# A change to a kernel

A Trainium2 kernel in raw Bass. Each change is traced through the code before it is run; then its result is given, and at the end why.

## The inputs

The reference program's inputs, by name, type and shape:

~~~text
x: float32 [6250, 128]
src: int32 [106250]
dst: int32 [106250]
edge_attr_20: float32 [106250, 20]
edge_weight: float32 [106250]
L0_gnn_W: float32 [128, 128]
L0_gnn_b: float32 [128]
L0_gnn_gamma: float32 [128]
L0_gnn_beta: float32 [128]
L1_gnn_W_in2f: float32 [128, 128]
L1_gnn_W_f1: float32 [128, 20]
L1_gnn_b_f1: float32 [128]
L1_gnn_W_f2: float32 [128, 128]
L1_gnn_b_f2: float32 [128]
L1_gnn_W_o1: float32 [128, 128]
L1_gnn_b_o1: float32 [128]
L1_gnn_W_o2: float32 [128, 128]
L1_gnn_b_o2: float32 [128]
L2_gnn_theta_w: float32 [4, 128, 128]
L2_gnn_theta_b: float32 [4, 128]
L2_gnn_phi_w: float32 [4, 128, 128]
L2_gnn_phi_b: float32 [4, 128]
L3_gnn_W1: float32 [128, 128]
L3_gnn_b1: float32 [128]
L3_gnn_W2: float32 [128, 128]
L3_gnn_b2: float32 [128]
~~~

## The kernel

This version passes the check below. Parts that the changes do not touch are left out, as marked.

~~~python
import concourse.bass as bass
from concourse import mybir
from contextlib import ExitStack
P = 128
N = 6250
E = 106250
F = 128
K_ATTR = 20
NT = -(-N // P)
N_PAD = NT * P
GROUP = 7
SIZES = [6] * 7 + [5, 2]
STARTS = [sum(SIZES[:g]) for g in range(len(SIZES))]
NG = len(SIZES)
GN = GROUP * P
UNROLL = 32
HALF = 16
T = -(-E // (P * UNROLL)) * UNROLL
ITERS = T // UNROLL
# ... lines 20 to 26 stand in the diff
TB = -(-T // P)
BLOCK = 32
BLOCKS = T // BLOCK
BIG = 1.0e38
EPS = 1e-5
ALPHA = 0.01
SMU_S = 2.0 ** 0.5 * 2.5 * (1 - ALPHA)
SMU_G = (1 - ALPHA) / SMU_S
ROW_SUM = E_PAD
ROW_MAX = E_PAD + 1
# ... lines 37 to 42 stand in the diff
def gnn_kernel(nc, x, src, dst, edge_attr, edge_weight, w0, b0, gamma, beta, w_in2f, w_f1, b_f1,
               w_f2, b_f2, w_o1, b_o1, w_o2, b_o2, theta_w, theta_b, phi_w, phi_b, w1, b1, w2, b2, out):
    f32, i32, u32, bf16 = mybir.dt.float32, mybir.dt.int32, mybir.dt.uint32, mybir.dt.bfloat16
    ALU = mybir.AluOpType
    ACT = mybir.ActivationFunctionType
    ds = bass.ds
    ctx = ExitStack()
    with ctx:
        def sb(name, shape, dt=f32):
            return ctx.enter_context(nc.sbuf_tensor(name, shape, dt))
# ... lines 53 to 55 left out
        def sem(name, phase=True):
            s = ctx.enter_context(nc.semaphore(name))
            if phase:
                cleared.append(s)
            return s
        def wait(eng, s, value):
            if not isinstance(value, int) or value > 0:
                eng.wait_ge(s, value)
        def hold(eng, s, value):
            if not isinstance(value, int) or value > 0:
                eng.wait_ge(s, value)
                if not isinstance(value, int):
                    eng.sem_inc(held[eng.engine], 1)
        table = dram("table", (N_PAD, F))
# ... lines 70 to 79 left out
        BASE = sb("BASE", [P, NT, F])
# ... lines 81 to 84 left out
        SRCF = sb("SRCF", [P, T])
        SCAT = sb("SCAT", [P, T])
        ident = sb("ident", [P, P])
        ones = sb("ones", [P, P])
        ones_bf = sb("ones_bf", [2, P], bf16)
        lower = sb("lower", [P, P])
        iota_p = sb("iota_p", [P, 1])
        iota_bf = sb("iota_bf", [P, P], bf16)
        iota_i = sb("iota_i", [P, P], i32)
        iota_pi = sb("iota_pi", [P, 1], i32)
        zeros = sb("zeros", [P, HALF * F])
# ... lines 96 to 102 stand in the diff
            v = WORK[:, k * (T + 8):k * (T + 8) + T + 1]
            return v if dt == f32 else v.bitcast(dt)
        SRC, DP, LOI, HII = (field(k, i32) for k in range(4))
        SRC_LO, SRC_HI, DSTF = (field(k) for k in range(4, 7))
        LOB, HIB = field(7, bf16), field(8, bf16)
        deg = sb("deg", [P, NT])
        last_pad = sb("last_pad", [P, NT + 1])
        dinv = sb("dinv", [P, NT])
        tmpn = sb("tmpn", [P, 8, NT])
        idx_sum = sb("idx_sum", [P, NT], i32)
        idx_max = sb("idx_max", [P, NT], i32)
        idx_first = sb("idx_first", [P, NT], i32)
        seg = sb("seg", [P, 4])
        idx_patch = sb("idx_patch", [P, 1], i32)
        first_dst = sb("first_dst", [P, 1], i32)
        cont_cols = sb("cont_cols", [P, 2, P])
        CONT = sb("CONT", [P, P])
        CHAIN = sb("CHAIN", [P, P])
# ... lines 121 to 128 stand in the diff
        FE = sb("FE", [P, 2, GROUP, F])
        FT = sb("FT", [P, 2, GN])
        raw = NR[:, :, :, :].rearrange("p a b f -> p (a b) f")
        stats = sb("stats", [P, 2 * NG, 6])
        mv = sb("mv", [P, 2, GROUP, 2])
        norm = sb("norm", [P, 2, 3, GROUP])
        bnp = sb("bnp", [P, 8])
        WT = sb("WT", [P, 2, F])
        WO1 = sb("WO1", [P, F])
        WO2G = sb("WO2G", [P, F])
# ... lines 139 to 141 left out
        WE = sb("WE", [P, LAYERS, 2 * F])
# ... lines 143 to 153 left out
        AT = sb("AT", [P, 2, CQ, KA])
# ... lines 155 to 160 left out
        SROW = sb("SROW", [2, 2, HALF * P], bf16)
        banks = [ctx.enter_context(nc.psum_tensor(f"bank{i}", [P, 1024], f32)) for i in range(4)]
        def gsl(g, first=0, n=None):
            a = STARTS[g] + first
            return slice(a, a + (SIZES[g] if n is None else n))
        def group_rows(ap, g):
            return ap[gsl(g).start * P:gsl(g).stop * P, :].rearrange("(t p) f -> p t f", p=P)
        def bank(i, n=1):
            return banks[i // 2][:, i % 2 * 512:(i % 2 + n) * 512]
        loads_s, loads_a, consts = sem("loads_s"), sem("loads_a"), sem("consts")
        order_v, order_p, order_a = sem("order_v"), sem("order_p"), sem("order_a")
        pe_done, cp_done = sem("pe_done"), sem("cp_done")
        blocks_ready, blocks_out = sem("blocks_ready"), sem("blocks_out")
        hot, counted = sem("hot"), sem("counted")
# ... lines 175 to 181 stand in the diff
        attr_in = [sem(f"attr_in{i}") for i in range(2)]
        acc_in = [sem(f"acc_in{i}") for i in range(2)]
        spread, compared = sem("spread"), sem("compared")
        attr_turned, attr_sb = sem("attr_turned"), sem("attr_sb")
        hidden, gelu_done, filtered = sem("hidden"), sem("gelu_done"), sem("filtered")
        expanded, messaged = sem("expanded"), sem("messaged")
        summed, totalled = sem("summed"), sem("totalled")
        held = {e.engine: sem(f"held_{n}") for n, e in (("sp", nc.sync), ("pool", nc.gpsimd))}
        based, bn_ready, bn_root, bn_done = sem("based"), sem("bn_ready"), sem("bn_root"), sem("bn_done")
        rows_used, var_ready, std_ready = sem("rows_used"), sem("var_ready"), sem("std_ready")
        norm_ready, feat_ready = sem("norm_ready"), sem("feat_ready")
        turned, turned_sb = sem("turned"), sem("turned_sb")
# ... lines 194 to 200 stand in the diff
        x_in = sem("x_in", phase=False)
        added = [sem(f"added{k}", phase=False) for k in range(ACCS)]
        class Total:
            gathers = 0
            rows = [0, 0]
            patches = 0
        total = Total()
        def clear():
            with nc.Block() as block:
                @block.sync
# ... lines 211 to 221 left out
        class Steps:
# ... lines 223 to 227 left out
            def join(self):
                wait(self.eng, self.s, self.n)
            def then(self, ins):
                self.did(ins)
                self.join()
        with nc.Block() as block:
            @block.gpsimd
            def _(pool):
# ... lines 236 to 241 left out
                st.did(pool.iota(iota_pi[:], [[1, 1]], base=0, channel_multiplier=1))
                st.did(pool.iota(iota_i[:], [[1, P]], base=0, channel_multiplier=0))
                st.join()
                pool.affine_select(out=ident[:], in_=ones[:], compare_op=ALU.is_equal, fill=0.0,
                                   base=0, pattern=[[-1, P]], channel_multiplier=1)
                pool.affine_select(out=lower[:], in_=ones[:], compare_op=ALU.is_ge, fill=0.0,
                                   base=0, pattern=[[-1, P]], channel_multiplier=1)
                pool.affine_select(out=upper[:], in_=ones[:], compare_op=ALU.is_ge, fill=0.0,
                                   base=0, pattern=[[1, P]], channel_multiplier=-1)
            @block.vector
            def _(dve):
# ... lines 253 to 256 left out
                dve.memset(ones_bf[:], 1.0)
# ... lines 258 to 300 left out
        with nc.Block() as block:
            @block.tensor
            def _(pe):
                for k in range(NW):
                    wait(pe, cp_done, k - 3)
                    nc.tensor.transpose(bank(k % 4)[:, 0:F], raw[:, k, :], ident[:]).then_inc(pe_done, 1)
# ... lines 307 to 309 left out
                for l in range(LAYERS):
                    for k, first in ((4 + l, True), (4 + LAYERS + l, False)):
                        m = nc.tensor.matmul(bank(5)[:, l * F:(l + 1) * F], ones[0:1, :], rowb[:, k, :],
                                             start=first, stop=not first)
                m.then_inc(pe_done, 1)
                pe.wait_ge(order_p, 1)
                pe.wait_ge(cp_done, NW)
                for j in range(QUAD):
                    nc.tensor.transpose(bank(j)[0:KA, 0:F], WB[:, j, :], ident[:])
# ... lines 319 to 322 left out
                m.then_inc(pe_done, 1)
            @block.scalar
            def _(act):
                for k in range(NW):
                    act.wait_ge(pe_done, k + 1)
                    p = bank(k % 4)[:, 0:F]
                    if k < 2:
                        last = act.copy(WT[:, k, :], p)
                    elif k in (2, 4):
                        g, lin = (WF2G, WF2L) if k == 2 else (WO2G, WO2L)
                        act.activation(g[:], p, ACT.Copy, scale=SMU_G)
                        last = act.activation(lin[:], p, ACT.Copy, scale=ALPHA)
                    elif k == 3:
                        last = act.copy(WO1[:], p)
                    else:
                        which, l = divmod(k - 5, LAYERS)
                        last = act.copy(WE[:, l, 0:F] if which == 0 else BASE[:, l, :], p)
                    last.then_inc(cp_done, 1)
                act.wait_ge(pe_done, NW + 1)
                act.copy(bias_o2[:], bank(4)[:, 0:F])
                act.copy(bias_g[:, :, :].rearrange("p a b -> p (a b)"), bank(4)[:, F:3 * F])
                act.copy(bias_e[:, :, :].rearrange("p a b -> p (a b)"), bank(5))
                act.wait_ge(pe_done, NW + 2)
                for j in range(QUAD):
                    act.copy(W1Q[:, j, :], bank(j)[0:KA, 0:F])
                    act.copy(W21Q[:, j, :], bank(4 + j)[0:KA, 0:F] if j > 1 else bank(j)[0:KA, F:2 * F])
                act.activation(cols[:, 5:6], cols[:, 4:5], ACT.Copy, scale=SMU_S)
            @block.gpsimd
            def _(pool):
# ... lines 352 to 356 left out
                pool.affine_select(out=G[:, 0, :], in_=ones[:], compare_op=ALU.is_equal, fill=0.0,
                                   base=1, pattern=[[-1, P]], channel_multiplier=1)
                pool.affine_select(out=G[:, 1, :], in_=ones[:], compare_op=ALU.is_ge, fill=0.0,
                                   base=1 - P, pattern=[[-1, P]], channel_multiplier=1)
            @block.vector
            def _(dve):
# ... lines 363 to 366 left out
                st.did(dve.tensor_copy(SRCF[:], SRC[:, 0:T]))
# ... lines 368 to 385 left out
                st.did(dve.tensor_tensor(SRC_HI[:, 0:T], SRCF[:], SRC_LO[:, 0:T], ALU.subtract))
# ... lines 387 to 394 left out
        OL = WORK[:, 0:BLOCKS * P // 2].bitcast(bf16)
        ohl = OL.rearrange("p (t n) -> p t n", t=BLOCKS)
        OH = WORK[:, BLOCKS * P // 2:BLOCKS * (P + NT + 1) // 2].bitcast(bf16)
        ohh = OH.rearrange("p (t n) -> p t n", t=BLOCKS)[:, :, 0:NT]
        first_free = BLOCKS * (P + NT + 1) // 2
        SRC_T = WORK[:, first_free:first_free + TB * P].bitcast(bf16)
        assert first_free + TB * P <= 4 * (T + 8)
        srct = SRC_T[:, 0:2 * TB * P].rearrange("t (k b p) -> t k b p", k=2, b=TB)
        BLK = NR[:, :, :, :].rearrange("p a b f -> p (a b f)")[:, 0:NT * BLOCK]\
# ... lines 404 to 407 left out
        def table_row(ap, column):
            return bass.IndirectOffsetOnAxis(column.bitcast(u32), 0)
        def node_stats(dve, st, g):
# ... lines 411 to 414 left out
            wait(dve, feat_ready, g - 1)
# ... lines 416 to 419 left out
        def node_scale(dve, st, g):
            s, n = g % 2, SIZES[g]
            dve.wait_ge(std_ready, g + 1)
            st.then(dve.reciprocal(norm[:, s, 1, 0:n], norm[:, s, 0, 0:n]))
            dve.scalar_tensor_tensor(norm[:, s, 2, 0:n], mv[:, s, 0:n, 0], -1.0, norm[:, s, 1, 0:n],
                                     ALU.mult, ALU.mult).then_inc(norm_ready, 1)
        def node_norm(act, g):
# ... lines 427 to 430 left out
            wait(act, turned, g - 1)
            for t in range(n):
                i = act.activation(FE[:, s, t, :], X[:, STARTS[g] + t, :], ACT.Relu,
                                   bias=norm[:, s, 2, t:t + 1], scale=norm[:, s, 1, t:t + 1])
            i.then_inc(feat_ready, 1)
        def turn_features(pe, g, b, source=None):
            for t in range(SIZES[g]):
                m = nc.tensor.transpose(bank(b + t // 4)[:, t % 4 * P:(t % 4 + 1) * P],
                                        FE[:, g % 2, t, :] if source is None else source(t), ident[:])
            return m
        def copy_turned(act, g, b):
            act.wait_ge(turned, g + 1)
            wait(act, projected, g - 1)
# ... lines 444 to 446 left out
        def store_table(sp):
            for g in range(NG):
                sp.wait_ge(table_ready, g + 1)
                sp.dma_start(group_rows(table, g), TBL[:, gsl(g), :]).then_inc(table_out, 16)
        with nc.Block() as block:
            @block.vector
            def _(dve):
                st = Steps(dve, order_v)
                le, tile, upto, last, first, has, root, node = (tmpn[:, k, :] for k in range(8))
# ... lines 456 to 469 left out
                dve.wait_ge(pe_done, 1)
# ... lines 471 to 505 left out
                dve.wait_ge(pe_done, 2)
                st.then(dve.tensor_copy(first, bank(7)[:, 0:NT]))
                dve.tensor_tensor(deg[:], last_pad[:, 1:NT + 1], first, ALU.subtract).then_inc(cp_done, 1)
# ... lines 509 to 522 left out
                st.then(dve.tensor_single_scalar(last, last_pad[:, 1:NT + 1], -1.0, ALU.add))
                for o, row in ((idx_sum, ROW_SUM), (idx_max, ROW_MAX)):
                    st.then(dve.tensor_single_scalar(le, last, -float(row), ALU.add))
                    st.then(dve.tensor_tensor(le, le, has, ALU.mult))
                    st.then(dve.tensor_single_scalar(le, le, float(row), ALU.add))
                    st.then(dve.tensor_copy(o[:], le))
                st.then(dve.tensor_single_scalar(node, node, float(E_PAD), ALU.add))
                st.then(dve.tensor_tensor(le, first, node, ALU.subtract))
                st.then(dve.tensor_tensor(le, le, has, ALU.mult))
                st.then(dve.tensor_tensor(le, le, node, ALU.add))
# ... lines 533 to 538 left out
            def _(pe):
                def first_product(g):
                    pe.wait_ge(feat_ready, g + 1)
                    wait(pe, turned_sb, g)
                    turn_features(pe, g, 2).then_inc(turned, 1)
                    pe.wait_ge(turned_sb, g + 1)
                    wait(pe, evicted, g)
# ... lines 546 to 557 left out
                nc.tensor.matmul(bank(6)[:, 0:P], cont_cols[:, 0, :], ident[:], start=True, stop=True)
                nc.tensor.matmul(bank(6)[:, P:2 * P], cont_cols[:, 1, :], ident[:], start=True,
                                 stop=True).then_inc(pe_done, 1)
                first_product(0)
                for k in range(2 * TB):
                    which, b = divmod(k, TB)
                    w = min(P, T - b * P)
                    wait(pe, src_sb, k)
                    nc.tensor.transpose(bank(1)[0:w, 0:P], (SRC_HI, SRC_LO)[which][:, b * P:b * P + w],
                                        ident[:]).then_inc(src_turned, 1)
# ... lines 568 to 570 left out
                nc.tensor.matmul(bank(7)[:, 0:NT], G[:, 0, :], last_pad[:, 1:NT + 1], start=True, stop=False)
                nc.tensor.matmul(bank(7)[:, 0:NT], G[:, 1, :], last_pad[:, 0:NT], start=False,
                                 stop=True).then_inc(pe_done, 1)
                for g in range(NG):
                    pe.wait_ge(ht_scaled, g + 1)
                    wait(pe, table_ready, g - 1)
# ... lines 577 to 580 left out
            def _(act):
# ... lines 582 to 587 left out
                for g in range(NG):
# ... lines 589 to 594 left out
                    for k in range(2 * TB):
# ... lines 596 to 598 left out
                        act.copy(srct[0:w, which, b, :], bank(1)[0:w, 0:P]).then_inc(src_sb, 1)
# ... lines 600 to 603 left out
                for g in range(NG):
                    h = HT[:, STARTS[g] * P:(STARTS[g] + SIZES[g]) * P]
                    act.activation(h, h, ACT.Identity, bias=bnp[:, 6:7], scale=bnp[:, 4:5])\
# ... lines 607 to 610 left out
            def _(pool):
                pool.wait_ge(blocks_ready, 1)
                pool.wait_ge(blocks_out, 32)
                for k, tiles in enumerate(splits):
                    for t in tiles:
                        pool.indirect_dma_start(BLK[:, t, :], None, dst_blocks,
                                                table_row(dst_blocks, idx_first[:, t:t + 1]))\
                            .then_inc(rows_landed[k], 16)
                    total.rows[k] += 16 * len(tiles)
            @block.sync
            def _(sp):
                n = 0
                def store(o, i):
                    nonlocal n
                    sp.dma_start(o, i).then_inc(loads_s, 16)
                    n += 16
# ... lines 627 to 629 left out
                store(run_rows[ROW_SUM:ROW_SUM + 1, :], zeros[0:1, 0:F])
                store(run_rows[ROW_MAX:ROW_MAX + 1, :], neutral[0:1, :])
                store(attr_pad.rearrange("e k -> (e k)")[0:E * K_ATTR].rearrange("(a b) -> a b", a=50),
                      edge_attr.rearrange("e k -> (e k)").rearrange("(a b) -> a b", a=50))
                store(attr_pad[E:E + P, :], zeros[:, 0:K_ATTR])
                left = E_PAD - E - P
                if left > 0:
                    store(attr_pad[E + P:E_PAD, :], zeros[0:left, 0:K_ATTR])
                for k in range(ACCS):
                    rows = acc_dram[k].rearrange("(p t) f -> p (t f)", p=P)
                    for a, w in pieces((NT + 1) * F, HALF * F):
                        store(rows[:, a:a + w], zeros[:, 0:w])
                sp.wait_ge(src_sb, 2 * TB)
                for k in range(2):
                    rows = src_rows[k, :].rearrange("(t p) -> t p", p=P)
                    full = T // P
                    store(rows[0:full * P, :].rearrange("(b t) p -> t b p", t=P), srct[:, k, 0:full, :])
                    store(rows[full * P:T, :], srct[0:T - full * P, k, full, :])
# ... lines 648 to 651 left out
        def update(block, index, base, post, norm_x, weights, finish, before=None, scatter=False):
# ... lines 653 to 655 left out
            def firsts_out(pool, g):
                if g == 0:
                    for h in range(2):
                        pool.wait_ge(zeroed[h], 16 * ITERS)
                pool.wait_ge(table_ready, g + 1)
                for t in range(SIZES[g]):
                    k = STARTS[g] + t
                    pool.indirect_dma_start(fill_rows, table_row(fill_rows, idx_first[:, k:k + 1]),
                                            TBL[:, k, :], None).then_inc(firsts, 16)
            @block.gpsimd
            def _(pool):
                if "pool" in before:
                    before["pool"](pool)
                if index is not None:
                    for g in range(NG):
                        s = g % 2
                        wait(pool, rows_used, g - 1)
                        for t in range(SIZES[g]):
                            k = STARTS[g] + t
                            pool.indirect_dma_start(NR[:, s, t, :], None, run_rows,
                                                    table_row(run_rows, index[:, k:k + 1]))\
# ... lines 677 to 684 left out
            def _(dve):
# ... lines 686 to 688 left out
                def front(g):
                    s = g % 2
                    if index is not None:
                        dve.wait_ge(rows_landed[s], base[s] + 16 * sum(SIZES[s:g + 1:2]))
                        if not norm_x:
                            wait(dve, turned, g - 1)
# ... lines 695 to 726 left out
            def _(pe):
                if "pe" in before:
                    before["pe"](pe)
                for g in range(NG):
                    pe.wait_ge(feat_ready if norm_x else rows_used, g + 1)
                    wait(pe, turned_sb, g)
                    turn_features(pe, g, 0).then_inc(turned, 1)
                    pe.wait_ge(turned_sb, g + 1)
                    wait(pe, table_ready, g - 1 if len(weights) == 1 else g)
                    if on_v is not None and on_a is not None:
                        wait(pe, based, g)
                    for k, weight in enumerate(weights):
                        for t in range(SIZES[g]):
                            first = 2 + 2 * (k if len(weights) > 1 else g % 2)
                            m = nc.tensor.matmul(bank(first + t // 4)[:, t % 4 * F:(t % 4 + 1) * F],
                                                 FT[:, g % 2, t * P:(t + 1) * P], weight,
                                                 start=True, stop=True)
                    m.then_inc(projected, 1)
            @block.sync
            def _(sp):
                if "sp" in before:
                    before["sp"](sp)
# ... lines 749 to 776 stand in the diff
                pool.indirect_dma_start(run_rows, table_row(run_rows, idx_patch[:]), patch[:, 1, :], None)\
                    .then_inc(patched, 16)
# ... lines 779 to 807 stand in the diff
                                                     bank(q % 2)[:, j % QUAD * P:(j % QUAD + 1) * P],
# ... lines 809 to 815 stand in the diff
                st.then(dve.tensor_tensor(carry_t[:, 0, 1:P], bank(0)[:, 0:P - 1],
                                          (CONT_R if maximum else CONT)[:, 1:P],
                                          ALU.add if maximum else ALU.mult))
                dve.tensor_tensor_scan(carry_t[:, 1, :], (CHAIN_R if maximum else CHAIN)[:],
                                       carry_t[:, 0, :], neutral_value, op0, op1).then_inc(cp_done, 1)
                dve.wait_ge(pe_done, 2)
# ... lines 822 to 828 stand in the diff
                    st.join()
                    st.then(dve.tensor_tensor(SCAT[:], SCAT[:], trash, ALU.mult))
# ... lines 831 to 850 stand in the diff
            def sp_part(sp):
# ... lines 852 to 886 stand in the diff
            before = passing(maximum, times, total.patches + times * 32, leaders)
            base = [total.rows[s] + times * 16 * sum(SIZES[s::2]) for s in range(2)]
# ... lines 889 to 895 stand in the diff
        def post_gcn(bias):
            def post(dve, st, g, s):
                rows = NR[:, s, 0:SIZES[g], :]
                st.then(dve.tensor_tensor(rows, rows, TBL[:, gsl(g), :], ALU.add))
                st.then(dve.tensor_tensor(rows, rows, per_node(g), ALU.mult))
                if bias is None:
                    return dve.scalar_tensor_tensor(X[:, gsl(g), :], rows, 0.0, X[:, gsl(g), :],
                                                    ALU.max, ALU.add)
                return dve.tensor_tensor(FE[:, s, 0:SIZES[g], :], rows,
                                         bias_g[:, bias, :].unsqueeze(1).to_broadcast([P, SIZES[g], F]), ALU.add)
# ... lines 906 to 912 left out
        def plain_rows(act, g):
            for t, n, ps in products(g):
                i = act.copy(TBL[:, gsl(g, t, n), :], ps)
# ... lines 916 to 921 left out
        def edgeconv_rows(bias, theta_bank=2, phi_bank=4):
# ... lines 923 to 927 left out
            def on_a(act, g):
                for t, n, ps in products(g, theta_bank):
                    i = act.copy(TBL[:, gsl(g, t, n), :], ps)
# ... lines 931 to 934 left out
        QI = UNROLL // QUAD
        attr_view = attr_pad.rearrange("(p t) k -> p (t k)", t=T)
        with nc.Block() as block:
            @block.gpsimd
            def _(pool):
                pool.indirect_dma_start(HX[:, 2 * QUAD - 1, :], None, table,
                                        bass.IndirectOffsetOnAxis(first_dst[:].bitcast(u32), 0))\
                    .then_inc(patched, 16)
                def body(it):
                    for j in range(UNROLL):
                        h, a = j // HALF, j % ACCS
                        if j % HALF == 0:
                            hold(pool, staged, it * 2 + h + 1)
                        n = it * (16 * UNROLL // ACCS) + 16 * (j // ACCS)
                        hold(pool, added[a], n)
                        if j % QUAD == 0:
                            hold(pool, totalled, it * QI + j // QUAD + 1)
                        pool.indirect_dma_start(
                            acc_dram[a],
                            bass.IndirectOffsetOnAxis(stage[:, h, j % HALF:j % HALF + 1].bitcast(u32), 0),
                            TOT[:, j // QUAD % 2, a * F:(a + 1) * F], None, compute_op=ALU.add).then_inc(added[a], 16)
                body(0)
                with pool.Fori(1, ITERS) as it:
                    body(it)
# ... lines 959 to 961 left out
            def _(sp):
                def fill(c, h, part, used):
                    n = HALF // 2
                    hold(sp, expanded, used)
                    sp.dma_start(FILL[:, h, part * n:(part + 1) * n, :].rearrange("p t f -> p (t f)"),
                                 fill_view[:, ds((c * HALF + part * n) * F, n * F)]).then_inc(fill_in[h], 16)
                def body(it):
                    for h in range(2):
                        c = it * 2 + h
                        fill(c, h, 0, (c - 2) * HALF + HALF // 2)
                        hold(sp, attr_turned, (c - 1) * CQ)
                        sp.dma_start(AT[:, h, :, 0:KA - 1],
                                     attr_view[:, ds(c * HALF * K_ATTR, HALF * K_ATTR)]
                                     .rearrange("p (q k) -> p q k", q=CQ)).then_inc(attr_in[h], 16)
                        hold(sp, spread, (c - 1) * CQ)
                        sp.dma_start(SROW[:, h, :], src_rows[:, ds(c * HALF * P, HALF * P)])\
                            .then_inc(rows_in[h], 16)
                        fill(c, h, 1, (c - 1) * HALF)
                body(0)
                with sp.Fori(1, ITERS) as it:
                    body(it)
            @block.tensor
            def _(pe):
                def turn(it, q):
                    n, q = it * QI + q, q % (2 * QI)
                    h, k = q // CQ % 2, q % CQ
                    if k == 0:
                        pe.wait_ge(attr_in[h], (it + q // QI) * 16 + 16)
                    wait(pe, attr_sb, n)
                    nc.tensor.transpose(bank(0)[0:KA, 0:P], AT[:, h, k, :], ident[:])\
                        .then_inc(attr_turned, 1)
                def spread_src(it, q):
                    n, q = it * QI + q, q % (2 * QI)
                    h, k = q // CQ % 2, q % CQ
                    if k == 0:
                        pe.wait_ge(rows_in[h], (it + q // QI) * 16 + 16)
                    wait(pe, compared, (n - 1) * QUAD)
                    nc.tensor.matmul(bank(6 + q % 2), ones_bf[:], SROW[:, h, k * QUAD * P:(k + 1) * QUAD * P],
                                     start=True, stop=True).then_inc(spread, 1)
                def hide(it, q):
                    n = it * QI + q
                    pe.wait_ge(attr_sb, n + 1)
                    wait(pe, gelu_done, n - 1)
# ... lines 1005 to 1008 left out
                def filters(it, q):
                    n = it * QI + q
                    pe.wait_ge(gelu_done, n + 1)
                    wait(pe, messaged, (n - 1) * QUAD)
# ... lines 1013 to 1017 left out
                def sum_same(it, q):
                    n = it * QI + q
                    pe.wait_ge(compared, (n + 1) * QUAD)
                    pe.wait_ge(messaged, (n + 1) * QUAD)
                    wait(pe, totalled, n)
# ... lines 1023 to 1026 left out
                def body(it, first=False, last=False):
                    for q in range(QI):
                        if not last or q + 2 < QI:
                            turn(it, q + 2)
                            spread_src(it, q + 2)
                        if not last or q + 1 < QI:
                            hide(it, q + 1)
                        filters(it, q)
                        if not first or q > 0:
                            if q > 0:
                                sum_same(it, q - 1)
                            else:
                                sum_same(it - 1, QI - 1)
# ... lines 1040 to 1044 left out
                body(0, first=True)
                with pe.Fori(1, ITERS - 1) as it:
                    body(it)
                body(ITERS - 1, last=True)
                sum_same(ITERS - 1, QI - 1)
            @block.scalar
            def _(act):
                def copy_attr(it, q):
                    n = it * QI + q
                    act.wait_ge(attr_turned, n + 1)
                    wait(act, filtered, n - 3)
                    act.copy(ATT[:, q % 4, :], bank(0)[0:KA, 0:P]).then_inc(attr_sb, 1)
                def gelu(it, q):
                    n = it * QI + q
                    act.wait_ge(hidden, n + 1)
                    wait(act, filtered, n - 1)
                    act.activation(GH[:, q % 2, :], bank(2 + q % 2), ACT.Gelu, scale=SMU_S)\
                        .then_inc(gelu_done, 1)
                def copy_totals(it, q):
                    n = it * QI + q
                    act.wait_ge(summed, n + 1)
                    for a in range(ACCS):
                        wait(act, added[a], (n - 1) * 16)
                    act.copy(TOT[:, q % 2, :], bank(1)).then_inc(totalled, 1)
                def body(it, first=False, last=False):
                    for q in range(QI):
                        if q % CQ == 0:
                            h = q // CQ
                            for a in range(ACCS):
                                wait(act, added[a], (it * 2 + h - 1) * (16 * HALF // ACCS))
                            act.copy(stage[:, h, :], SCAT[:, ds(it * UNROLL + h * HALF, HALF)])\
                                .then_inc(staged, 1)
                        if not last or q + 2 < QI:
                            copy_attr(it, q + 2)
                        if not last or q + 1 < QI:
                            gelu(it, q + 1)
                        if not first or q > 0:
                            if q > 0:
                                copy_totals(it, q - 1)
                            else:
                                copy_totals(it - 1, QI - 1)
# ... lines 1086 to 1088 left out
                body(0, first=True)
                with act.Fori(1, ITERS - 1) as it:
                    body(it)
                body(ITERS - 1, last=True)
                copy_totals(ITERS - 1, QI - 1)
            @block.vector
            def _(dve):
                dve.wait_ge(patched, total.patches + 16)
                def expand(it, q):
                    n = it * QI + q
                    h = q // CQ % 2
                    for j in range(QUAD):
                        t, k, s = n * QUAD + j, q % CQ * QUAD + j, q % 2 * QUAD + j
                        if k == 0:
                            dve.wait_ge(fill_in[h], (it + q // QI) * 32 + 32)
                        wait(dve, messaged, t - 2 * QUAD + 1)
                        wait(dve, expanded, t)
                        dve.scalar_tensor_tensor(HX[:, s, :], HX[:, s - 1 if s else 2 * QUAD - 1, :],
                                                 KEEP[:, ds(t, 1)], FILL[:, h, k, :], ALU.mult, ALU.add)\
                            .then_inc(expanded, 1)
                        if j == 0:
                            dve.wait_ge(spread, n + 1)
                            wait(dve, summed, n - 3)
                        dve.scalar_tensor_tensor(SAME[:, q % 4, j, :],
                                                 bank(6 + q % 2)[:, j * P:(j + 1) * P], SRCF[:, ds(t, 1)],
                                                 lower[:], ALU.is_equal, ALU.mult).then_inc(compared, 1)
                def message(it, q):
                    n = it * QI + q
                    dve.wait_ge(filtered, n + 1)
                    wait(dve, summed, n - 1)
                    dve.wait_ge(expanded, (n + 1) * QUAD)
                    for j in range(QUAD):
                        dve.scalar_tensor_tensor(MSG[:, q % 2, j, :],
                                                 bank(4 + q % 2)[:, j * F:(j + 1) * F],
                                                 WEIGHT[:, ds(n * QUAD + j, 1)], HX[:, q % 2 * QUAD + j, :],
                                                 ALU.mult, ALU.mult).then_inc(messaged, 1)
                def body(it, last=False):
                    for q in range(QI):
                        if not last or q + 1 < QI:
                            expand(it, q + 1)
                        message(it, q)
                expand(0, 0)
                body(0)
                with dve.Fori(1, ITERS - 1) as it:
                    body(it)
# ... lines 1134 to 1150 left out
        with nc.Block() as block:
            @block.sync
            def _(sp):
                def table_rows(g):
                    sp.wait_ge(table_ready, g + 1)
                    sp.dma_start(group_rows(table, g), TBL[:, gsl(g), :]).then_inc(table_out, 16)
                for g in range(NG):
                    s = g % 2
                    wait(sp, agg_turned, g - 1)
# ... lines 1160 to 1199 left out
            def _(pe):
                for g in range(NG + 2):
                    s = g % 2
                    if g < NG:
                        pe.wait_ge(rows_used, g + 1)
                        wait(pe, based, g - 2)
                        turn_features(pe, g, 0, lambda t: ACC[:, s, 0, t, :]).then_inc(agg_turned, 1)
                    if g >= 2:
                        pe.wait_ge(feat_ready, g - 1)
                        wait(pe, table_ready, g - 2)
                        turn_features(pe, g - 2, 6).then_inc(turned, 1)
                    if g < NG:
                        pe.wait_ge(agg_sb, g + 1)
                        wait(pe, gelu_done, g)
# ... lines 1214 to 1218 left out
                    if g >= 2:
                        b = g - 2
                        pe.wait_ge(turned_sb, b + 1)
                        wait(pe, based, b)
# ... lines 1223 to 1228 left out
                    if g < NG:
                        pe.wait_ge(gelu_done, g + 1)
                        wait(pe, evicted, g)
# ... lines 1232 to 1267 left out
        last = passing(False, 0, total.patches)
        base = list(total.rows)
        with nc.Block() as block:
            @block.gpsimd
            def _(pool):
                last["pool"](pool)
                for g in range(NG):
                    s = g % 2
                    wait(pool, rows_used, g - 1)
# ... lines 1277 to 1282 left out
            def _(dve):
                st = Steps(dve, order_v)
                last["dve"](dve, st)
                for g in range(NG):
                    s = g % 2
                    rows = NR[:, s, 0:SIZES[g], :]
                    dve.wait_ge(rows_landed[s], base[s] + 16 * sum(SIZES[s:g + 1:2]))
# ... lines 1290 to 1327 left out
~~~

## The check

Each version is built for the chip and then run in the instruction-level simulator with its race detector on. The run must end, and the outputs must be finite and agree with the reference within bounds. A version can fail by a data race, a semaphore race, a deadlock, NaN or inf, wrong values, a read of memory that it has not written, or a refusal by the build. The simulator fills memory that was never written with NaN and refuses most reads of bytes that still belong to an earlier tile. The race detector takes semaphore waits and drains, with what follows from them, as order. Queue order serves between TensorE's matmuls and transposes, except in the row-tile case below; on another engine it does not order a compute instruction's write after an earlier compute instruction's read, whatever the distance. It also counts as data races, when nothing orders them, two engines on one PSUM bank and 32-partition quadrant, reads included; two matmuls from different row tiles of one tiling mode into one bank and quadrant; and two Pool instructions in which different Q7 cores both read or both write the same 16 partitions, the cores being counted from each operand's start partition. A wait on an engine's compute instruction covers its earlier compute instructions. Most reads of SBUF or PSUM bytes last written under another tensor's name are refused, padding included.

## Change 1, to the kernel above

~~~diff
--- before.py
+++ after.py
@@ -20,7 +20,10 @@
 E_PAD = P * T
 FULL = E // T
 REST = E - FULL * T
-RING = 8
+SLOTS = 32
+BUFS = 4
+SPAN = BUFS * HALF
+ROUNDS = T // SPAN
 QUAD = 4
 CQ = HALF // QUAD
 ACCS = 4
@@ -37,6 +40,7 @@
 LAYERS = 4
 KA = QUAD * K_ATTR + 1
 NW = 5 + 2 * LAYERS
+assert T % SPAN == 0 and SPAN == 2 * SLOTS
 assert sum(SIZES) == NT and max(SIZES) <= GROUP and T % BLOCK == 0 and E < E_PAD
 def pieces(n, per):
     return [(t, min(per, n - t)) for t in range(0, n, per)]
@@ -96,7 +100,7 @@
         neutral = sb("neutral", [2, F])
         no_node = sb("no_node", [1, BLOCK])
         WORK = sb("WORK", [P, 4 * HALF * F])
-        RUN = WORK[:, 0:2 * HALF * F].rearrange("p (h t f) -> p h t f", h=2, t=HALF)
+        RUN = WORK[:, :].rearrange("p (b t f) -> p b t f", b=BUFS, t=HALF)
         FILL = WORK[:, 2 * HALF * F:].rearrange("p (h t f) -> p h t f", h=2, t=HALF)
         ACC = WORK[:, 0:2 * ACCS * GROUP * F].rearrange("p (s k t f) -> p s k t f", s=2, k=ACCS, t=GROUP)
         def field(k, dt=f32):
@@ -121,8 +125,8 @@
         CONT_R = sb("CONT_R", [P, P])
         CHAIN_R = sb("CHAIN_R", [P, P])
         upper = CONT_R
-        stage = sb("stage", [P, 2, HALF], i32)
-        G = sb("G", [P, RING, F])
+        stage = sb("stage", [P, BUFS, HALF], i32)
+        G = sb("G", [P, 8, F])
         carry_t = sb("carry_t", [P, 2, P])
         patch = sb("patch", [P, 2, F])
         NR = sb("NR", [P, 2, GROUP, F])
@@ -175,7 +179,7 @@
         ht_scaled, ht_turned = sem("ht_scaled"), sem("ht_turned")
         src_turned, src_sb = sem("src_turned"), sem("src_sb")
         staged, reduced = sem("staged"), sem("reduced")
-        stored = [sem(f"stored{i}") for i in range(2)]
+        stored = [sem(f"stored{i}") for i in range(BUFS)]
         zeroed = [sem(f"zeroed{i}") for i in range(2)]
         rows_in = [sem(f"rows_in{i}") for i in range(2)]
         fill_in = [sem(f"fill_in{i}") for i in range(2)]
@@ -194,7 +198,7 @@
         projected, table_ready, evicted = sem("projected"), sem("table_ready"), sem("evicted")
         table_out = sem("table_out")
         agg_turned, agg_sb, agg_projected = sem("agg_turned"), sem("agg_sb"), sem("agg_projected")
-        landed = [sem(f"landed{i}", phase=False) for i in range(RING)]
+        landed = [sem(f"landed{i}", phase=False) for i in range(SLOTS)]
         rows_landed = [sem(f"rows_landed{i}", phase=False) for i in range(2)]
         patched = sem("patched", phase=False)
         firsts = sem("firsts", phase=False)
@@ -749,28 +753,30 @@
                 store_table(sp)
                 sp.wait_ge(table_out, 16 * NG)
         def passing(maximum, times, pbase, leaders=False):
-            base = total.gathers + times * (16 * T // RING)
+            base = total.gathers + times * (16 * T // SLOTS)
             scale = RESET if maximum else KEEP
             op0, op1 = (ALU.add, ALU.max) if maximum else (ALU.mult, ALU.add)
             neutral_value = -BIG if maximum else 0.0
             tail = ((0, 8), (8, 6), (14, 2))
-            stored_all = (16 * ITERS, 16 * (ITERS - 1 + len(tail)))
+            stored_all = [16 * ROUNDS] * (BUFS - 1) + [16 * (ROUNDS - 1 + len(tail))]
             def pool_part(pool):
                 def body(it):
-                    for j in range(UNROLL):
-                        h, s = j // HALF, j % RING
-                        if j % HALF == 0:
-                            hold(pool, staged, it * 2 + h + 1)
-                        if j % 2 == 0:
-                            hold(pool, reduced, it * UNROLL + j - RING + 2)
-                        pool.indirect_dma_start(G[:, s, :], None, table,
-                                                table_row(table, stage[:, h, j % HALF:j % HALF + 1]))\
-                            .then_inc(landed[s], 16)
+                    for j in range(SPAN):
+                        b, k = j // HALF, j % HALF
+                        if k == 0:
+                            c = it * BUFS + b
+                            hold(pool, staged, c + 1)
+                            hold(pool, stored[b], it * 16)
+                            hold(pool, reduced, (c - 1) * HALF)
+                        pool.indirect_dma_start(RUN[:, b, k, :], None, table,
+                                                table_row(table, stage[:, b, k:k + 1]))\
+                            .then_inc(landed[j % SLOTS], 16)
                 body(0)
-                with pool.Fori(1, ITERS) as it:
+                pool.addr_align(256)
+                with pool.Fori(1, ROUNDS) as it:
                     body(it)
-                for h in range(2):
-                    pool.wait_ge(stored[h], stored_all[h])
+                for b in range(BUFS):
+                    pool.wait_ge(stored[b], stored_all[b])
                 pool.indirect_dma_start(patch[:, 0, :], None, run_rows, table_row(run_rows, idx_patch[:]))\
                     .then_inc(patched, 16)
                 pool.wait_ge(cp_done, 2)
@@ -779,29 +785,28 @@
                 hold(pool, patched, pbase + 32)
             def act_part(act):
                 def body(it):
-                    for h in range(2):
-                        wait(act, reduced, (it * 2 + h - 1) * HALF)
-                        act.copy(stage[:, h, :], SRCF[:, ds(it * UNROLL + h * HALF, HALF)]).then_inc(staged, 1)
+                    for b in range(BUFS):
+                        wait(act, reduced, (it * BUFS + b - BUFS + 1) * HALF)
+                        act.copy(stage[:, b, :], SRCF[:, ds((it * BUFS + b) * HALF, HALF)]).then_inc(staged, 1)
                 body(0)
-                with act.Fori(1, ITERS) as it:
+                act.addr_align(256)
+                with act.Fori(1, ROUNDS) as it:
                     body(it)
             def dve_part(dve, st):
-                st.then(dve.memset(RUN[:, 1, HALF - 1, :], neutral_value))
+                st.then(dve.memset(RUN[:, BUFS - 1, HALF - 1, :], neutral_value))
                 def body(it):
-                    for j in range(UNROLL):
-                        h, k, s = j // HALF, j % HALF, j % RING
-                        t = it * UNROLL + j
-                        if k == 0:
-                            wait(dve, stored[h], it * 16)
-                        dve.wait_ge(landed[s], base + it * (16 * UNROLL // RING) + 16 * (j // RING + 1))
+                    for j in range(SPAN):
+                        b, k = j // HALF, j % HALF
+                        t = it * SPAN + j
+                        dve.wait_ge(landed[j % SLOTS], base + it * (16 * SPAN // SLOTS) + 16 * (j // SLOTS + 1))
                         wait(dve, reduced, t)
-                        hp, kp = (h, k - 1) if k else (1 - h, HALF - 1)
-                        dve.scalar_tensor_tensor(RUN[:, h, k, :], RUN[:, hp, kp, :], scale[:, ds(t, 1)],
-                                                 G[:, s, :], op0, op1).then_inc(reduced, 1)
+                        bp, kp = (b, k - 1) if k else ((b - 1) % BUFS, HALF - 1)
+                        dve.scalar_tensor_tensor(RUN[:, b, k, :], RUN[:, bp, kp, :], scale[:, ds(t, 1)],
+                                                 RUN[:, b, k, :], op0, op1).then_inc(reduced, 1)
                         if leaders:
                             q = j // QUAD
                             if j % QUAD == 0:
-                                dve.wait_ge(spread, it * (UNROLL // QUAD) + q + 1)
+                                dve.wait_ge(spread, it * (SPAN // QUAD) + q + 1)
                                 wait(dve, compared, t - QUAD)
                             dve.scalar_tensor_tensor(FT[:, 0, j % (2 * QUAD) * P:(j % (2 * QUAD) + 1) * P]
                                                      if j % (2 * QUAD) < GROUP else NR[:, 0, 0, :],
@@ -809,7 +814,8 @@
                                                      SRCF[:, ds(t, 1)], lower[:], ALU.is_equal, ALU.mult,
                                                      accum_out=SCAT[:, ds(t, 1)]).then_inc(compared, 1)
                 body(0)
-                with dve.Fori(1, ITERS) as it:
+                dve.addr_align(256)
+                with dve.Fori(1, ROUNDS) as it:
                     body(it)
                 st.then(dve.memset(carry_t[:, 0, :], neutral_value))
                 dve.wait_ge(pe_done, 1)
@@ -822,7 +828,7 @@
                 dve.wait_ge(patched, pbase + 16)
                 dve.tensor_tensor(patch[:, 1, :], patch[:, 0, :], bank(1)[:, 0:P], op1).then_inc(cp_done, 1)
                 if leaders:
-                    trash = FILL[:, 0, 0:7, :].rearrange("p a b -> p (a b)")[:, 0:T]
+                    trash = NR[:, :, :, :].rearrange("p a b f -> p (a b f)")[:, 0:T]
                     st.then(dve.tensor_single_scalar(seg[:, 3:4], iota_p[:], float(N_PAD), ALU.add))
                     st.did(dve.tensor_single_scalar(SCAT[:], SCAT[:], 1.0, ALU.is_equal))
                     st.did(dve.tensor_scalar(trash, SRCF[:], seg[:, 3:4], None, ALU.subtract))
@@ -831,20 +837,20 @@
                     st.then(dve.tensor_scalar(SCAT[:], SCAT[:], seg[:, 3:4], None, ALU.add))
             def pe_part(pe):
                 def body(it):
-                    for q in range(UNROLL // QUAD):
-                        h, k = q // CQ, q % CQ
+                    for q in range(SPAN // QUAD):
+                        c, k = q // CQ, q % CQ
                         if k == 0:
-                            pe.wait_ge(rows_in[h], it * 16 + 16)
-                        wait(pe, compared, it * UNROLL + (q - 1) * QUAD)
-                        nc.tensor.matmul(bank(q % 2), ones_bf[:], SROW[:, h, k * QUAD * P:(k + 1) * QUAD * P],
+                            pe.wait_ge(rows_in[c % 2], it * (8 * BUFS) + 16 * (c // 2) + 16)
+                        wait(pe, compared, it * SPAN + (q - 1) * QUAD)
+                        nc.tensor.matmul(bank(q % 2), ones_bf[:], SROW[:, c % 2, k * QUAD * P:(k + 1) * QUAD * P],
                                          start=True, stop=True).then_inc(spread, 1)
                 if leaders:
                     body(0)
-                    with pe.Fori(1, ITERS) as it:
+                    with pe.Fori(1, ROUNDS) as it:
                         body(it)
                     pe.wait_ge(compared, T)
                 pe.wait_ge(reduced, T)
-                nc.tensor.transpose(bank(0)[:, 0:P], RUN[:, 1, HALF - 1, :], ident[:]).then_inc(pe_done, 1)
+                nc.tensor.transpose(bank(0)[:, 0:P], RUN[:, BUFS - 1, HALF - 1, :], ident[:]).then_inc(pe_done, 1)
                 pe.wait_ge(cp_done, 1)
                 nc.tensor.transpose(bank(1)[:, 0:P], carry_t[:, 1, :], ident[:]).then_inc(pe_done, 1)
                 pe.wait_ge(cp_done, 2)
@@ -852,35 +858,36 @@
                 def load_src(c, h):
                     hold(sp, spread, (c - 1) * CQ)
                     sp.dma_start(SROW[:, h, :], src_rows[:, ds(c * HALF * P, HALF * P)]).then_inc(rows_in[h], 16)
-                def store(c, h, first, n):
+                def store(c, b, first, n):
                     hold(sp, reduced, c * HALF + first + n)
                     sp.dma_start(run_view[:, ds((c * HALF + first) * F, n * F)],
-                                 RUN[:, h, first:first + n, :].rearrange("p t f -> p (t f)")).then_inc(stored[h], 16)
+                                 RUN[:, b, first:first + n, :].rearrange("p t f -> p (t f)")).then_inc(stored[b], 16)
                 def body(it, last=False):
-                    for h in range(2):
-                        c = it * 2 + h
+                    for b in range(BUFS):
+                        c = it * BUFS + b
                         if leaders:
-                            if not (last and h == 1):
-                                load_src(c + 1, 1 - h)
-                            hold(sp, zeroed[h], it * 16)
+                            if not (last and b == BUFS - 1):
+                                load_src(c + 1, (b + 1) % 2)
+                            hold(sp, zeroed[b % 2], it * (8 * BUFS) + 16 * (b // 2))
                             hold(sp, reduced, c * HALF + HALF // 2)
                             sp.dma_start(fill_view[:, ds(c * HALF * F, HALF * F)], zeros[:])\
-                                .then_inc(zeroed[h], 16)
-                        if last and h == 1:
+                                .then_inc(zeroed[b % 2], 16)
+                        if last and b == BUFS - 1:
                             for first, n in tail:
-                                store(c, h, first, n)
+                                store(c, b, first, n)
                         else:
-                            store(c, h, 0, HALF)
+                            store(c, b, 0, HALF)
                 if leaders:
                     load_src(0, 0)
                 body(0)
-                with sp.Fori(1, ITERS - 1) as it:
+                sp.addr_align(256)
+                with sp.Fori(1, ROUNDS - 1) as it:
                     body(it)
-                body(ITERS - 1, last=True)
-                for h in range(2):
-                    sp.wait_ge(stored[h], stored_all[h])
+                body(ROUNDS - 1, last=True)
+                for b in range(BUFS):
+                    sp.wait_ge(stored[b], stored_all[b])
                     if leaders:
-                        sp.wait_ge(zeroed[h], 16 * ITERS)
+                        sp.wait_ge(zeroed[b % 2], 16 * ITERS)
             return {"pool": pool_part, "act": act_part, "dve": dve_part, "pe": pe_part, "sp": sp_part}
         def layer(maximum, index, post, norm_x, weights, finish, times=0, runs=1, leaders=False,
                   scatter=False):
@@ -889,7 +896,7 @@
             with nc.Block() as block:
                 update(block, index, base, post, norm_x, weights, finish, before, scatter)
             clear()
-            total.gathers += runs * (16 * T // RING)
+            total.gathers += runs * (16 * T // SLOTS)
             total.patches += runs * 32
             for s in range(2):
                 total.rows[s] += runs * 16 * sum(SIZES[s::2])
~~~

### Trace

1. Hunks in order.
   - Constants: RING goes; SLOTS=32, BUFS=4, SPAN=64, ROUNDS=T//SPAN appear, with an assert.
   - RUN widens from half of WORK to all of it (four chunks). FILL keeps the second half.
   - stage becomes four chunks; G is fixed at 8 rows.
   - stored becomes 4 semaphores, landed 32.
   - pool_part: gathers go straight into RUN, with new holds on staged, stored and reduced.
   - act_part: stage index and reduced wait.
   - dve_part: in-place scan over RUN, landed counts, trash moved from FILL to NR.
   - pe_part: rows_in counts and the RUN row that is transposed.
   - sp_part: stores, zeroed and load_src over four chunks.
   - layer: the gathers total.
   - `addr_align(256)` before several loops.

2. Sizes. 106250/4096 rounds up to 26, so T=832, ITERS=26, ROUNDS=13. 832 = 13*64 and 64 = 2*32, so the assert holds. WORK has 8192 floats per partition, and four chunks of 16*128 fill it exactly. stage grows by 128 bytes per partition and G does not grow. The semaphores grow by 26.

3. Does a gather overwrite a RUN row still in use? Chunk c waits for `stored[b]` at it*16 and `reduced` at (c-1)*HALF. For c=4 (it=1, b=0) that is stored[0]>=16, so chunk 0 is in DRAM, and reduced>=48, so chunks 0 to 2 are scanned. Row RUN[0,15] was last read by t=16, which is covered. For c=51 (it=12, b=3) it is stored[3]>=192 and reduced>=800, again past chunk 47 and its successor. `hold(pool, stored[b], it * 16)` closes the store side.

4. What of the seed row? `dve.memset(RUN[:, BUFS - 1, HALF - 1, :], ...)` is read by t=0, through `(b - 1) % BUFS` = 3. Chunk 3 overwrites that row only after reduced>=32. Those increments come from DVE instructions behind the memset, which was joined through st.then. That write is ordered.

5. Landed counts. Slot j%32 is used twice a round. At it=0, j=0 DVE waits base+16; at j=32, base+32; at it=12, j=63, base+12*32+32 = base+416. 16*T//SLOTS is 416, which matches the base and total formulas. Can two gathers on one slot be in flight? Slot 0 is reused by chunk c+2, whose gather waits reduced>=(c+1)*16, after DVE consumed chunk c. Each slot has one transfer outstanding, which is what the Trainium skill's DMA text asks of a completion semaphore.

6. Stage reuse. ACT waits reduced>=(c-3)*16 before refilling stage[b]. Chunk c-4 was fully reduced, hence its gathers landed and their index reads are done. For c=4 the wait is 16. The cycle pool → DVE → sp → pool also advances: chunk 4 needs only chunk 0 stored and chunk 2 reduced, none of which needs chunk 4. There is no deadlock here.

7. Leader side. rows_in for c=0..3 waits it*32 + 16, 16, 32, 32, matching two loads per parity per round. load_src(c+1) waits spread>=c*4, which ends the matmuls on chunk c-1, the previous user of that SROW half. zeroed[b%2] before the zeroing of b=2 in round it is it*32+16; the final 13*32 = 416 = 16*ITERS. stored_all is 208 for three buffers and 16*15 = 240 for the last, whose tail sends three stores. The counts agree.

8. The in-place scan has three SBUF operands starting at partition 0, with in1 and out identical element for element, and scale from a column. It is an ordinary operand set. The final PE transpose reads RUN[3,15] after reduced>=832, and 831%64 = 63 gives b=3, k=15.

9. Trash. FILL can no longer be used while stores read RUN, so the line becomes `trash = NR[:, :, :, :].rearrange(...)[:, 0:T]`, columns 0 to 831 of 1792. Who else touches NR in this block? `update` calls `before["pool"](pool)` and then, for g=0, `wait(pool, rows_used, g - 1)` is wait(-1), which emits nothing, and gathers into `NR[:, s, t, :]` with s=0, t=0..5: columns 0 to 767. Is that gather ordered after DVE's use of trash?

10. Follow both sides. DVE: `dve.wait_ge(patched, pbase + 16)`, then the patch tensor_tensor with `.then_inc(cp_done, 1)` bringing cp_done to 2, and only then, if leaders, the seg write, `tensor_scalar(trash, SRCF...)`, the join and `tensor_tensor(SCAT[:], SCAT[:], trash, ...)`. Pool: `pool.wait_ge(cp_done, 2)`, the indirect write of patch to run_rows, `hold(pool, patched, pbase + 32)`, end of pool_part, then the NR gathers. The second patched increment comes from Pool's own DMA. Nothing after the cp_done increment on DVE is waited for by Pool before the gather.

11. Could the semaphore cover the later instructions? A wait covers the instruction and its earlier ones; the trash write and read are later. Could index be None in the leaders layer? The printed layer calls are left out, but layer always adds `runs * 16 * sum(SIZES[s::2])` to total.rows, counting these gathers, and passing exists to fill run_rows for them. Pool's zeroed waits sit in firsts_out and order only sp's fills. In the old code trash lay in FILL, which no gather writes.

12. Consequence. The DVE write and read of NR columns 0..767 and the gather's write to the same bytes are unordered. In time the patch DMA's roughly 2 µs may let DVE finish first, yet the detector goes by waits. If the gather landed first, trash would also corrupt rows or SCAT.

13. Remaining place: the leader scan's `NR[:, 0, 0, :]` output precedes cp_done 2 on DVE, so the Pool gathers are ordered after it. Whether `addr_align` is accepted cannot be told from the printed lines; nothing printed speaks against it.

14. Weighing: the ring counts, the stores and the seed row close. The open fault is the trash buffer in NR against the first gathers of group 0, unordered on every schedule of the leaders layer. The forecast is a data race reported there.

Verdict before the run: it fails with a data race (chance of passing: 7 in 100).

### Result

The version failed with a data race.

~~~text
RaceCondition: Single-core race (core 0)
WRITE(NR) without proper synchronization with prior op READ(NR) which is DVE instruction #1956, but this WRITE is only synchronized with DVE instructions through #1952. The current op is SDMA packets on SWDGE queue 0 (qPoolDynamic) engines 0,1,2,3,4,5,6,7,8,9,10,11,12,13,14,15 (#883 on engine 0).
Prior Instruction I-3572 : DVE TensorTensor wait:S[order_v]>=6 out=[dt.float32@SCAT_set:[[832, 128], [1, 832]]] in=[dt.float32@SCAT_set:[[832, 128], [1, 832]], dt.float32@NR_set:[[1792, 128], [1, 832]]] op=AluOpType.mult  update:S[order_v]++1
Current Instruction I-1980 :  PL DMACopy out=[dt.float32@NR_set:[[1792, 128], [1, 128]]] in=[dt.float32@run_rows_set:[[128, 106498], [1, 128]], dt.uint32@idx_sum_set:[[49, 128], [1, 1]], R[Pool_last_index_1978]] queue=qPoolDynamic mode=Copy oob_is_err=True cce_op=AluOpType.bypass single_packet=False ant_dge_precooked=False  update:S[rows_landed0]+=16
~~~

## Trying a fix

Steps 9 to 11 found this fault: prior DVE #1956, I-3572, reads 832 NR columns as `trash`; Pool's gather I-1980 writes columns 0 to 127, ordered only through #1952. A repair can supply scratch outside the gathers. The change freed G, whose 8 * 128 = 1024 columns hold T = 832.

~~~diff
--- before.py
+++ after.py
@@ -829,5 +829,5 @@
                 dve.tensor_tensor(patch[:, 1, :], patch[:, 0, :], bank(1)[:, 0:P], op1).then_inc(cp_done, 1)
                 if leaders:
-                    trash = NR[:, :, :, :].rearrange("p a b f -> p (a b f)")[:, 0:T]
+                    trash = G[:, :, :].rearrange("p a f -> p (a f)")[:, 0:T]
                     st.then(dve.tensor_single_scalar(seg[:, 3:4], iota_p[:], float(N_PAD), ALU.add))
                     st.did(dve.tensor_single_scalar(SCAT[:], SCAT[:], 1.0, ALU.is_equal))
~~~

With the ring gone, no printed line of the leaders layer touches G, and its earlier values were already overwritten by gathers before the change, so nothing should rely on them. The gathers into NR no longer meet `trash`. No count or space total moves. The remaining risks are a left-out use of G or a view of it in this layer, and a second fault beyond this point, since the run stopped early. Both weigh little. Chance of passing: 85 in 100.

The patched version passed the check.

The pass confirms the cure: the gathers write NR, the scratch now lies in G, and no printed line of this layer uses G; whether a left-out line does is a guess that the pass supports. No order is added and no part of the change is given up. Scratch outside the gathers was not the only possible repair: a wait by Pool for DVE's last read of `trash`, before the first gather into NR, would also order the pair, though no run tested it. By the waits on `stored` and `patched`, the old FILL line would likely serve too, but no run tested it. The patched version was not run on a chip.

## Why change 1 failed

The rule comes from the code and the message: a wait on `cp_done` covers DVE up to the instruction that incremented it, nothing later. Pool's later hold on `patched` adds nothing, since Pool's own DMA raises it.

In the earlier passing kernel trash lay in FILL, which no gather of this block writes.

On a chip nothing orders the pair either. The Trainium skill's architecture overview calls unsynchronised access to one memory a real hazard: a gather landing early gives wrong SCAT, or the trash write spoils gathered rows. Whether the timing lets that happen is not run.

The trace in hindsight. The forecast was right. Steps 9 and 10 decided it: they found the overlap and followed Pool past `cp_done` 2 to the first gather.

Step 9 is false in "FILL can no longer be used while stores read RUN". Pool waits for every `stored[b]` before the patch gather that raises `patched`, and DVE waits `patched` at pbase + 16 before trash, so no store reads RUN by then.

The counts recompute: 416 landed, 208 and 240 stored, 832 = 13*64, 26 more semaphores.

Step 11 could only infer that index is not None, the layer calls being left out; `idx_sum` in the message confirms it. Step 13's doubt on `addr_align` is settled too: the failing version was built and run, and the patched version passed with those lines in place.

To carry over. When scratch moves to another buffer, list every other reader and writer of those bytes in the same block. Each must be ordered on one side or the other: finished before the scratch is first written, or started after a wait or an explicit drain that covers the scratch's final use, not just an earlier instruction of the same engine.
